# A change to a kernel

A Trainium2 kernel in raw Bass. Each change is traced through the code before it is run; then its result is given, and at the end why.

## The inputs

From the reference program:

~~~python
kernel_name = 'mk_lm_tower_d1_tok_ids768_r4_c0c599'
~~~

The reference program's inputs, by name, type and shape:

~~~text
x: int32 [16, 128]
L0_tok_word_table: float32 [50257, 192]
L0_tok_pos_table: float32 [128, 192]
L0_tok_gamma: float32 [192]
L0_tok_beta: float32 [192]
L0_attn_xpos: int32 [4, 256]
L0_attn_ln1_w: float32 [192]
L0_attn_ln1_b: float32 [192]
L0_attn_qkv1_w: float32 [576, 192]
L0_attn_qkv2_w: float32 [576, 192]
L0_attn_proj_w: float32 [192, 192]
L0_attn_proj_b: float32 [192]
L0_attn_rms_w: float32 [192]
L0_attn_lam1: float32 [1, 12, 1, 1]
L0_attn_lam2: float32 [1, 12, 1, 1]
L0_attn_ln2_w: float32 [192]
L0_attn_ln2_b: float32 [192]
L0_attn_fc1_w: float32 [768, 192]
L0_attn_fc1_b: float32 [768]
L0_attn_fc2_w: float32 [192, 768]
L0_attn_fc2_b: float32 [192]
L0_ffn_Wg: float32 [192, 8]
L0_ffn_W1: float32 [8, 192, 1024]
L0_ffn_W2: float32 [8, 512, 192]
~~~

## The kernel

This version passes the check below. Parts that the changes do not touch are left out, as marked.

~~~python
from contextlib import ExitStack
import numpy as np
import concourse.bass as bass
from concourse import mybir
ALU = mybir.AluOpType
ACT = mybir.ActivationFunctionType
AX = mybir.AxisListType
F32 = mybir.dt.float32
BF16 = mybir.dt.bfloat16
I32 = mybir.dt.int32
U32 = mybir.dt.uint32
ds = bass.ds
P = 128
B, S, V, D = 16, 128, 12564, 192
KH = D // 2
NH, HD = 12, 16
NHS = 2 * NH
G = 4
NG = B // G
GT = G * P
MLP = 4 * D
MT = MLP // P
FQK = 2 * NHS * HD
QT = FQK // P
PARTS = 3
E, TOPK, HF = 8, 2, 512
N = B * S
CAP = int(1.2 * N / E)
EROWS = 640
ECAP = TOPK * CAP
SLOT_ROWS = E * EROWS
ZERO_ROW = SLOT_ROWS
DROP_ROW = SLOT_ROWS + P
XROWS = DROP_ROW + TOPK * N
YROWS = SLOT_ROWS + P
ST = 5
LN_EPS, RMS_EPS, LAMBDA_INIT = 1e-5, 1e-6, 0.1
Q_SLOTS = (0, 1, 2, 0, 0, 1)
K_SLOTS = (0, 1, 0, 1, 2, 0)
KS = len(Q_SLOTS) * HD
KM = KS + PARTS
class Inputs:
    def __init__(self, ap):
        self.ids = ap["ids"]
        self.table = ap["table"]
        self.pos = ap["pos"]
        self.gamma = ap["gamma"]
        self.beta = ap["beta"]
        self.ln1 = ap["ln1"]
        self.ln2 = ap["ln2"]
        self.wqk = ap["wqk"]
        self.wv = ap["wv"]
        self.proj = ap["proj"]
        self.projb = ap["projb"]
        self.rmsw = ap["rmsw"]
        self.lam1 = ap["lam1"]
        self.lam2 = ap["lam2"]
        self.fc1 = ap["fc1"]
        self.fc1b = ap["fc1b"]
        self.fc2 = ap["fc2"]
        self.fc2b = ap["fc2b"]
        self.wg = ap["wg"]
        self.w1 = ap["w1"]
        self.w2 = ap["w2"]
class Scratch:
    def __init__(self, nc):
        self.qk = nc.dram_tensor("qk_parts", (2, PARTS, HD, NHS, N), BF16, kind="Internal").ap()
        self.xbuf = nc.dram_tensor("slots_in", (XROWS, D), F32, kind="Internal").ap()
        self.ybuf = nc.dram_tensor("slots_out", (YROWS, D), F32, kind="Internal").ap()
class Resident:
    def __init__(self, sb):
        self.h0 = sb("h0", [P, B, D])
        self.x1 = sb("x1", [P, B, D])
        self.v = sb("v", [P, B, D])
        self.o = sb("o", [P, B, D])
        self.xg = sb("xg", [P, B, D])
        self.logits = sb("logits", [P, B, E])
        self.gate = sb("gate", [P, TOPK, B])
        self.fetch = sb("fetch", [P, TOPK, B], I32)
        self.ident = sb("ident", [P, P])
# ... lines 81 to 87 stand in the diff
        self.wproj = sb("wproj", [KH, 2, D])
        self.wfc1 = sb("wfc1", [KH, 2, MLP])
        self.wfc2 = sb("wfc2", [P, MT, D])
        self.wg = sb("wg", [KH, 2, E])
        self.rmsw = sb("rmsw", [KH, 2])
        self.ln2 = sb("ln2", [KH, 2, 2])
        self.fc1b = sb("fc1b", [P, MT])
def credit(engine, *sems):
    for sem in sems:
        engine.nop().then_inc(sem, 1)
class Steps:
    def __init__(self, engine, sem, start=0):
        self.engine, self.sem, self.start, self.n = engine, sem, start, 0
    def mark(self, instruction):
        instruction.then_inc(self.sem, 1)
        self.n += 1
    def settle(self):
        self.engine.wait_ge(self.sem, self.start + self.n)
def over_tiles(row, n):
    return row.unsqueeze(1).broadcast_to([P, n, D])
def moments(dve, steps, stats, mean, var, t):
    me, mo = stats[:, :, 1], stats[:, :, 4]
    n = stats.shape[1]
    a, b, c = t[:, 0, 0:n], t[:, 1, 0:n], t[:, 2, 0:n]
    dve.tensor_tensor(a, me, mo, ALU.subtract)
    dve.tensor_tensor(b, me, mo, ALU.add)
    steps.mark(dve.tensor_tensor(c, stats[:, :, 2], stats[:, :, 5], ALU.add))
    steps.settle()
    dve.tensor_scalar(mean, b, 0.5, None, ALU.mult)
    steps.mark(dve.scalar_tensor_tensor(out=a, in0=a, scalar=0.25, in1=a, op0=ALU.mult, op1=ALU.mult))
# ... lines 118 to 123 stand in the diff
        ids = sb("ids", [P, B], I32)
        emb, normed = m.o, m.xg
        pos = sb("pos", [P, D])
        gamma = sb("gamma", [P, D])
        beta = sb("beta", [P, D])
        lam = sb("lam", [P, 2, NH])
        ln1 = sb("ln1", [KH, 2, 2])
# ... lines 131 to 196 stand in the diff
            pool.wait_ge(ids_in, 16)
            for b in range(B):
                pool.indirect_dma_start(
# ... lines 200 to 209 stand in the diff
                    steps.mark(pool.affine_select(out=m.ident[:], in_=m.ident[:], compare_op=ALU.not_equal, fill=1.0,
                                                  base=0, pattern=[[-1, P]], channel_multiplier=1))
                    pool.affine_select(out=m.before[:], in_=m.ones[:], compare_op=ALU.is_gt, fill=0.0,
                                       base=0, pattern=[[1, P]], channel_multiplier=-1)
# ... lines 214 to 263 stand in the diff
                for k in range(2):
# ... lines 265 to 335 stand in the diff
            pe.wait_ge(w_in, 16 * 3)
            def turn(g):
                pe.wait_ge(normed_ready, g + 1)
                if g:
                    pe.wait_ge(hT_ready, g)
                for k in range(2):
                    for t in range(G):
                        last = pe.transpose(psT[0:KH, k, t * P:(t + 1) * P],
                                            normed[:, g * G + t, k * KH:(k + 1) * KH], m.ident[:])
                last.then_inc(turned, 1)
            turn(0)
            for g in range(NG):
# ... lines 348 to 361 stand in the diff
                    for t in range(2 * i, 2 * i + 2):
                        for k in range(2):
# ... lines 364 to 369 stand in the diff
PAIR_LOADS = len(runs(Q_SLOTS)) + len(runs(K_SLOTS))
def load_pair(engine, scratch, qs, ks, stacked, pair, par, half):
    H = slice(half * NHS // 2, (half + 1) * NHS // 2)
    for side, (dst, slots) in enumerate(((qs, Q_SLOTS), (ks, K_SLOTS))):
        for slot, part, n in runs(slots):
            src = scratch.qk[side, part:part + n].rearrange("c r h t -> (c r) h t")
            engine.dma_start(dst[slot * HD:(slot + n) * HD, par, H, :],
                             src[:, H, ds(pair * 2 * P, 2 * P)]).then_inc(stacked[par][half], 16)
def attention_phase(nc, m, scratch, qs, ks, stacked):
    R = NH // 2
    HH = NHS // 2
    with ExitStack() as ctx:
        sb = lambda n, s, d=F32: ctx.enter_context(nc.sbuf_tensor(n, s, d))
        ps = lambda n, s, d=F32: ctx.enter_context(nc.psum_tensor(n, s, d))
        sem = lambda n: ctx.enter_context(nc.semaphore(n))
        ex = sb("ex", [P, 6, 512])
        vcur = sb("vcur", [P, 2, NH, 32])
        nmax = sb("nmax", [P, 2, HH])
        nrest = sb("nrest", [P, 2, HH])
        mparts = sb("mparts", [P, 2, 2 * PARTS, HH], BF16)
        mT = sb("mT", [PARTS * HH, 2, P], BF16)
        oT = sb("oTB", [P, 3, 2 * P])
        rs = sb("rs", [P, 6, 4])
        o1 = sb("o1", [P, 3, 4, HD])
        o2 = sb("o2", [P, 3, 4, HD])
        psS = ps("psS", [P, 2, 4, P])
        psE = ps("psE", [P, 2, 4, P])
        psO = ps("psO", [P, 4, 256])
        psR = ps("psR", [P, 8, P])
        psM = [psO[0:2 * PARTS * HH, 3, i * P // 2:(i + 1) * P // 2].bitcast(BF16) for i in range(2)]
        max_in = [[sem(f"max_in{i}_{j}") for j in range(2)] for i in range(4)]
        sums_set, zeros_set, v_cur = sem("sums_set"), sem("zeros_setB"), sem("v_cur")
        s_ready, s_max, m_split, m_turned, mT_ready = (sem(x) for x in ("s_ready", "s_max", "m_split", "m_turned", "mT_ready"))
        st_ready, exp_ready, pv_ready, oT_ready, o_turned, o_normed = (
            sem(x) for x in ("st_ready", "exp_ready", "pv_ready", "oT_ready", "o_turned", "o_normed"))
        dve_step = sem("dve_stepB")
        block = ctx.enter_context(nc.Block())
        DM, DN = 2 * 3, 3
        TURNS = B // 4
        def rows(engine, step):
            for c in range(4):
                step(c, 0, c)
            with engine.Fori(1, TURNS - 1) as i:
                for c in range(4):
                    step(4 * i + c, i, c)
            for c in range(4):
                step(B - 4 + c, TURNS - 1, c)
        def exists(b):
            return not isinstance(b, int) or 0 <= b < B
        def passed(engine, signal, value):
            if not isinstance(value, int) or value > 0:
                engine.wait_ge(signal, value)
        @block.sync
        def _(sp):
            def maxima(b, i, c, half):
                sp.wait_ge(mT_ready, 2 * b + half + 1)
                for t in range(PARTS):
                    sp.dma_start(qs[KS + t:KS + t + 1, c // 2, half * HH:(half + 1) * HH, (c % 2) * P:(c % 2 + 1) * P],
                                 mT[t * HH:(t + 1) * HH, half, :]).then_inc(max_in[c][half], 16)
            for half in range(2):
                maxima(0, 0, 0, half)
            def step(b, i, c):
                for half in range(2):
                    if exists(b + 1):
                        maxima(b + 1, i, (c + 1) % 4, half)
                    if c % 2 == 1 and (not isinstance(i, int) or i < TURNS - 1):
                        sp.wait_ge(st_ready, R * b + (half + 1) * R // 2)
                        load_pair(sp, scratch, qs, ks, stacked, 2 * i + c // 2 + 2, c // 2, half)
            rows(sp, step)
        @block.gpsimd
        def _(pool):
            pool.memset(vcur[:], 1.0).then_inc(sums_set, 1)
            pool.wait_ge(sums_set, 1)
            pool.memset(mparts[:, :, PARTS:, :], 0.0).then_inc(zeros_set, 1)
            pool.wait_ge(zeros_set, 1)
# ... lines 445 to 454 left out
        def _(pe):
            def scores(b, c, r):
                par, T = c // 2, slice((c % 2) * P, (c % 2 + 1) * P)
                passed(pe, s_max, b * R + r - 1)
                for x in range(4):
                    h = 4 * r + x
                    last = pe.matmul(psS[:, r % 2, x, :], qs[0:KS, par, h, T], ks[0:KS, par, h, T],
# ... lines 462 to 491 left out
            def step(b, i, c):
                par, T = c // 2, slice((c % 2) * P, (c % 2 + 1) * P)
                for r in range(R):
                    passed(pe, exp_ready, R * b + r - 1)
                    if r % (R // 2) == 0:
                        pe.wait_ge(max_in[c][r // (R // 2)], 16 * PARTS * (i + 1))
                    for x in range(4):
                        h = 4 * r + x
                        last = pe.matmul(psE[:, r % 2, x, :], ks[0:KM, par, h, T], qs[0:KM, par, h, T],
# ... lines 501 to 522 left out
            pe.wait_ge(zeros_set, 1)
# ... lines 524 to 534 left out
        def _(act):
            def turn_maxima(b, i, c, half):
                act.wait_ge(m_turned, 2 * b + 2 + half + 1)
                act.wait_ge(max_in[c][half], 16 * PARTS * (i + 1))
                nc.scalar.activation(mT[:, half, :], psM[half][0:PARTS * HH, :], ACT.Copy).then_inc(mT_ready, 1)
            def keep(b, bank):
                act.wait_ge(pv_ready, 2 * b + 1 + bank)
                H = slice(0, 2) if bank == 0 else slice(2, 3)
                if bank == 0:
                    passed(act, o_turned, b)
                nc.scalar.activation(oT[:, H, :], psO[:, H, :], ACT.Copy).then_inc(oT_ready, 1)
            def step(b, i, c):
                for r in range(R):
# ... lines 548 to 550 left out
                    nc.scalar.activation(ex[:, r, :].rearrange("p (x q) -> p x q", x=4), psE[:, r % 2], ACT.Exp,
                                         scale=HD ** -0.5).then_inc(exp_ready, 1)
# ... lines 553 to 557 left out
            for half in range(2):
                act.wait_ge(m_turned, half + 1)
                nc.scalar.activation(mT[:, half, :], psM[half][0:PARTS * HH, :], ACT.Copy).then_inc(mT_ready, 1)
# ... lines 561 to 563 left out
        def _(dve):
            def maximum(b, r, st):
# ... lines 566 to 577 left out
                st.settle()
                st.mark(dve.tensor_tensor(w, n, mparts[:, half, 0, :], ALU.subtract))
                st.settle()
                st.mark(dve.tensor_copy(mparts[:, half, 1, :], w))
                st.settle()
                dve.tensor_tensor(mparts[:, half, 2, :], w, mparts[:, half, 1, :], ALU.subtract).then_inc(m_split, 1)
            def norm(b, st):
                dve.wait_ge(o_turned, b + 1)
                o = psR[:, 0:6, :].rearrange("p (g s) (h w) -> p g s h w", s=2, h=4)
                r4 = rs[:].rearrange("p (g s) h -> p g s h", s=2)
                st.mark(dve.reciprocal(rs[:], psR[:, 0:6, :].rearrange("p x (h w) -> p x h w", h=4)[:, :, :, HD]))
                st.settle()
                st.mark(dve.tensor_tensor(r4[:, :, 1, :], r4[:, :, 1, :], m.nlam[:].rearrange("p (g h) -> p g h", g=3), ALU.mult))
                st.settle()
                wide = lambda s: r4[:, :, s, :].unsqueeze(3).broadcast_to([P, 3, 4, HD])
                dve.tensor_tensor(o1[:], o[:, :, 0, :, 0:HD], wide(0), ALU.mult)
                st.mark(dve.tensor_tensor(o2[:], o[:, :, 1, :, 0:HD], wide(1), ALU.mult))
                st.settle()
                dve.tensor_tensor(m.o[:, ds(b, 1), :].rearrange("p o d -> p (o d)"),
                                  o1[:].rearrange("p g h d -> p (g h d)"),
                                  o2[:].rearrange("p g h d -> p (g h d)"), ALU.add).then_inc(o_normed, 1)
# ... lines 599 to 615 left out
def mlp_phase(nc, m):
    with ExitStack() as ctx:
        sb = lambda n, s, d=F32: ctx.enter_context(nc.sbuf_tensor(n, s, d))
        ps = lambda n, s, d=F32: ctx.enter_context(nc.psum_tensor(n, s, d))
        sem = lambda n: ctx.enter_context(nc.semaphore(n))
        staged = sb("staged", [P, 2, G, D])
        fT = sb("fT", [KH, 2, 2, GT])
        gT = sb("gT", [P, 2, MT, GT])
        stats = sb("statsC", [P, B, 6])
        small = sb("smallC", [P, 3, B])
        mv = sb("mvC", [P, 4, B])
        mean, var, std, rr = (mv[:, i, :] for i in range(4))
# ... lines 628 to 631 left out
        var_ready, std_ready, staged_ready, turned, fT_ready, y_ready, y_kept, rows_ready = (
            sem(x) for x in ("var_ready", "std_ready", "staged_ready", "turnedC", "fT_ready", "y_ready", "y_kept", "rows_ready"))
        g_ready, gelu_ready, pool_step, dve_step, l_ready = (sem(x) for x in ("g_ready", "gelu_ready", "pool_stepC", "dve_stepC", "l_ready"))
        block = ctx.enter_context(nc.Block())
        ROUNDS = [(s, g) for s in range(3) for g in range(NG)]
        @block.vector
        def _(dve):
            st = Steps(dve, dve_step)
            n = 0
            for s in range(3):
                src = (m.o, m.x1, m.h0)[s]
                if s:
                    pass
                for b in range(B):
                    if s and b % G == 0:
                        dve.wait_ge(rows_ready, NG * (s - 1) + b // G + 1)
                    last = dve.bn_stats(stats[:, b, :], src[:, b, :])
                st.mark(last)
                st.settle()
                last = moments(dve, st, stats[:], mean, var, small)
                if s == 0:
                    st.mark(last)
                    st.mark(dve.tensor_tensor(std, mean, mean, ALU.mult))
                    st.settle()
                    last = dve.tensor_tensor(var, var, std, ALU.add)
                last.then_inc(var_ready, 1)
                dve.wait_ge(std_ready, s + 1)
                st.mark(dve.reciprocal(rr, std))
                st.settle()
                def stage(g):
                    k = NG * s + g
                    if k >= 2:
                        dve.wait_ge(turned, k - 1)
                    for t in range(G):
                        b = g * G + t
                        if s == 0:
                            last = dve.tensor_scalar(staged[:, k % 2, t, :], src[:, b, :], rr[:, b:b + 1], None, ALU.mult)
                        else:
                            dst = staged[:, k % 2, t, :] if s == 1 else m.xg[:, b, :]
                            last = dve.tensor_scalar(dst, src[:, b, :], mean[:, b:b + 1], rr[:, b:b + 1],
                                                     ALU.subtract, ALU.mult)
                    last.then_inc(staged_ready, 1)
                stage(0)
                for g in range(NG):
                    if g + 1 < NG:
# ... lines 677 to 679 left out
                    for i in range(2):
                        dve.wait_ge(y_ready, n + 1)
                        b = g * G + 2 * i
                        x = m.x1[:, b:b + 2, :]
                        dst = x if s == 0 else m.o[:, b:b + 2, :]
                        dve.tensor_tensor(dst, psY[:, i, 0:2 * D].rearrange("p (b d) -> p b d", b=2), x,
                                          ALU.add).then_inc(y_kept, 1)
# ... lines 687 to 690 left out
        def _(pool):
            st = Steps(pool, pool_step)
            for g in range(NG):
                x = m.x1[:, g * G:(g + 1) * G, :]
                pool.wait_ge(y_kept, 2 * (g + 1))
                pool.tensor_tensor(x, x, over_tiles(m.projb[:], G), ALU.add).then_inc(rows_ready, 1)
            for g in range(NG):
                h, y = m.h0[:, g * G:(g + 1) * G, :], m.o[:, g * G:(g + 1) * G, :]
                st.mark(pool.tensor_tensor(h, h, over_tiles(m.fc2b[:], G), ALU.add))
                st.settle()
                pool.wait_ge(y_kept, 2 * NG + 2 * (g + 1))
                pool.tensor_tensor(h, h, y, ALU.add).then_inc(rows_ready, 1)
        @block.scalar
        def _(act):
            for s in range(3):
                act.wait_ge(var_ready, s + 1)
                nc.scalar.activation(std, var, ACT.Sqrt, bias=m.eps[:, 1:2] if s == 0 else m.eps[:, 0:1]).then_inc(std_ready, 1)
                for g in range(NG):
                    k = NG * s + g
                    act.wait_ge(turned, k + 1)
                    if k >= 2:
                        act.wait_ge(y_ready, 2 * (k - 1) if k - 2 < 2 * NG else 4 * NG + k - 2 * NG - 1)
                    for h in range(2):
                        src, dst = psT[0:KH, h, :], fT[:, k % 2, h, :]
                        if s == 0:
                            last = nc.scalar.activation(dst, src, ACT.Identity, scale=m.rmsw[:, h:h + 1])
                        elif s == 1:
                            last = nc.scalar.activation(dst, src, ACT.Identity, bias=m.ln2[:, 1, h:h + 1], scale=m.ln2[:, 0, h:h + 1])
                        else:
                            last = nc.scalar.activation(dst, src, ACT.Identity)
                    last.then_inc(fT_ready, 1)
                    if s == 1:
                        for j in range(MT):
                            n = g * MT + j
                            act.wait_ge(g_ready, n + 1)
                            if j == 0 and g >= 2:
                                act.wait_ge(y_ready, 2 * NG + 2 * (g - 1))
                            nc.scalar.activation(gT[:, g % 2, j, :], psG[:, n % 3, :], ACT.Gelu,
                                                 bias=m.fc1b[:, j:j + 1]).then_inc(gelu_ready, 1)
        @block.tensor
        def _(pe):
            def turn(k):
                s, g = ROUNDS[k]
                pe.wait_ge(staged_ready, k + 1)
                if k:
                    pe.wait_ge(fT_ready, k)
                for h in range(2):
                    for t in range(G):
                        src = staged[:, k % 2, t, :] if s < 2 else m.xg[:, g * G + t, :]
                        last = pe.transpose(psT[0:KH, h, t * P:(t + 1) * P], src[:, h * KH:(h + 1) * KH], m.ident[:])
                last.then_inc(turned, 1)
            n = 0
            turn(0)
            for k, (s, g) in enumerate(ROUNDS):
                pe.wait_ge(fT_ready, k + 1)
                if s == 1:
                    for j in range(MT):
                        q = g * MT + j
                        if q >= 3:
                            pe.wait_ge(gelu_ready, q - 2)
                        for h in range(2):
                            last = pe.matmul(psG[:, q % 3, :], m.wfc1[:, h, j * P:(j + 1) * P], fT[:, k % 2, h, :],
                                             start=(h == 0), stop=(h == 1))
                        last.then_inc(g_ready, 1)
                if g + 1 < NG:
                    turn(k + 1)
                if s == 2:
                    for t in range(G):
                        b = g * G + t
                        for h in range(2):
                            last = pe.matmul(psL[:, b * E:(b + 1) * E], fT[:, k % 2, h, t * P:(t + 1) * P], m.wg[:, h, :],
                                             start=(h == 0), stop=(h == 1))
                    last.then_inc(y_ready, 1)
                    if g == NG - 1:
                        pe.wait_ge(y_ready, 4 * NG + NG)
                        pe.nop().then_inc(l_ready, 1)
                    continue
                if s == 1:
                    pe.wait_ge(gelu_ready, MT * (g + 1))
                for i in range(2):
                    if n >= 2:
                        pe.wait_ge(y_kept, n - 1)
                    for t in range(2 * i, 2 * i + 2):
                        out = psY[:, i, (t % 2) * D:(t % 2 + 1) * D]
                        T = slice(t * P, (t + 1) * P)
                        if s == 0:
                            for h in range(2):
                                last = pe.matmul(out, fT[:, k % 2, h, T], m.wproj[:, h, :], start=(h == 0), stop=(h == 1))
                        else:
                            for j in range(MT):
                                last = pe.matmul(out, gT[:, g % 2, j, T], m.wfc2[:, j, :], start=(j == 0), stop=(j == MT - 1))
                    last.then_inc(y_ready, 1)
                    n += 1
                if g == NG - 1:
                    turn(k + 1)
def route_phase(nc, m, scratch):
    with ExitStack() as ctx:
        sb = lambda n, s, d=F32: ctx.enter_context(nc.sbuf_tensor(n, s, d))
        sem = lambda n: ctx.enter_context(nc.semaphore(n))
# ... lines 790 to 805 left out
        psC = ctx.enter_context(nc.psum_tensor("psC", [P, TOPK, B, E], F32))
        lane_set, hot_ready, counted, gap_ready, exp_ready, send_ready, sent = (
            sem(x) for x in ("lane_set", "hot_ready", "counted", "gap_ready", "exp_readyD", "send_ready", "sent"))
        dve_step = sem("dve_stepD")
        block = ctx.enter_context(nc.Block())
        @block.gpsimd
        def _(pool):
# ... lines 813 to 819 left out
            for k in range(TOPK):
                for b in range(B):
                    pool.indirect_dma_start(
                        out=scratch.xbuf, out_offset=bass.IndirectOffsetOnAxis(ap=send[:, k, b:b + 1], axis=0),
# ... lines 824 to 838 left out
        def _(dve):
# ... lines 840 to 843 left out
            st.settle()
# ... lines 845 to 847 left out
            st.settle()
# ... lines 849 to 851 left out
            st.mark(dve.tensor_tensor(den[:], best[:, :, 1], best[:, :, 0], ALU.subtract))
            st.settle()
# ... lines 854 to 859 left out
            st.settle()
            dve.tensor_copy(hotb[:], hot[:]).then_inc(hot_ready, 1)
            dve.wait_ge(exp_ready, 1)
            st.mark(dve.tensor_scalar(den[:], e1[:], 1.0, None, ALU.add))
            st.settle()
            st.mark(dve.reciprocal(m.gate[:, 0, :], den[:]))
            st.settle()
            st.mark(dve.tensor_tensor(m.gate[:, 1, :], m.gate[:, 0, :], e1[:], ALU.mult))
# ... lines 868 to 885 left out
            dve.tensor_tensor(send[:], t1[:], gone[:], ALU.add).then_inc(send_ready, 1)
            dve.tensor_scalar(m.fetch[:], alt[:], float(ZERO_ROW), None, ALU.add)
def expert_phase(nc, io, m, scratch):
    with ExitStack() as ctx:
        sb = lambda n, s, d=F32: ctx.enter_context(nc.sbuf_tensor(n, s, d))
        ps = lambda n, s, d=F32: ctx.enter_context(nc.psum_tensor(n, s, d))
        sem = lambda n: ctx.enter_context(nc.semaphore(n))
# ... lines 893 to 902 left out
        w_in = [sem(f"w_inE{i}") for i in range(2)]
        rows_in = [sem(f"rows_in{i}") for i in range(2)]
        y_out = [sem(f"y_out{i}") for i in range(2)]
        turned, xT_ready, up_ready, silu_ready, act_ready, down_ready, y_kept = (
            sem(x) for x in ("turnedE", "xT_ready", "up_ready", "silu_ready", "act_ready", "down_ready", "y_keptE"))
        act_zeroed, y_free = sem("act_zeroed"), sem("y_free")
# ... lines 909 to 916 left out
        def _(sp):
            def load(e, c):
                sp.dma_start(rows[:, c], scratch.xbuf[ds(e * EROWS, EROWS), :].rearrange("(t p) d -> p t d", p=P)).then_inc(rows_in[c], 16)
                sp.dma_start(w1[:, c], io.w1[ds(e * D, D), :].rearrange("(k p) n -> p k n", k=2)).then_inc(w_in[c], 16)
                sp.dma_start(w2[:, c], io.w2[ds(e * HF, HF), :].rearrange("(k p) n -> p k n", k=HT)).then_inc(w_in[c], 16)
# ... lines 922 to 938 left out
        def _(pe):
            def step(e, c, i):
# ... lines 941 to 946 left out
                pe.wait_ge(w_in[c], 32 * (i + 1))
                pe.wait_ge(xT_ready, ST * (e + 1) + 1)
                for u in range(UPS):
                    j, k = u // TOPK, u % TOPK
                    T = slice(k * CAP, (k + 1) * CAP)
# ... lines 952 to 968 left out
        def _(act):
            def step(e, c, i):
# ... lines 971 to 975 left out
                for t in range(ST):
                    act.wait_ge(down_ready, ST * e + t + 1)
                    nc.scalar.activation(y[:, c, t, :], psY[:, t % 2, 0:D], ACT.Copy).then_inc(y_kept, 1)
# ... lines 979 to 984 left out
        def _(dve):
            def step(e, c, i):
# ... lines 987 to 990 left out
                for u in range(UPS):
                    j, k = u // TOPK, u % TOPK
                    dve.wait_ge(silu_ready, UPS * e + u + 1)
                    dve.tensor_tensor(act_[:, c, j, k * CAP:(k + 1) * CAP], psU[:, 2 * (u % 2), 0:CAP], silu[:, u % 2, :],
                                      ALU.mult).then_inc(act_ready, 1)
            credit(dve, xT_ready, act_ready)
            loop(dve, step)
def combine_phase(nc, m, scratch, out):
    with ExitStack() as ctx:
        sem = lambda n: ctx.enter_context(nc.semaphore(n))
        back = ctx.enter_context(nc.sbuf_tensor("back", [P, TOPK, B, D], F32))
        fetched = [sem(f"fetched{b}") for b in range(B)]
        first, done, stored = sem("first"), sem("done"), sem("stored")
# ... lines 1004 to 1012 left out
        def _(dve):
            for b in range(B):
                dve.wait_ge(fetched[b], 16 * TOPK)
                h = m.h0[:, b, :]
                dve.scalar_tensor_tensor(out=h, in0=back[:, 0, b, :], scalar=m.gate[:, 0, b:b + 1], in1=h,
                                         op0=ALU.mult, op1=ALU.add).then_inc(first, 1)
                dve.wait_ge(first, b + 1)
                dve.scalar_tensor_tensor(out=h, in0=back[:, 1, b, :], scalar=m.gate[:, 1, b:b + 1], in1=h,
                                         op0=ALU.mult, op1=ALU.add).then_inc(done, 1)
        @block.sync
        def _(sp):
            for g in range(NG):
                sp.wait_ge(done, G * (g + 1))
                T = slice(g * G, (g + 1) * G)
                sp.dma_start(out[T].rearrange("b p d -> p b d"), m.h0[:, T, :]).then_inc(stored, 16)
            sp.wait_ge(stored, 16 * NG)
def build(nc, io, out):
    scratch = Scratch(nc)
    with ExitStack() as ctx:
        def sb(n, s, d=F32):
            return ctx.enter_context(nc.sbuf_tensor(n, s, d))
        m = Resident(sb)
        with nc.sbuf_tensor("qs", [P, 2, NHS, 2 * P], BF16) as qs, nc.sbuf_tensor("ks", [P, 2, NHS, 2 * P], BF16) as ks:
            stacked = [[ctx.enter_context(nc.semaphore(f"stacked{i}_{j}")) for j in range(2)] for i in range(2)]
# ... lines 1037 to 1042 left out
def kernel(**inputs):
# ... lines 1044 to 1061 left out
    arrays, io = {}, {}
    for name, x in laid.items():
        x = np.ascontiguousarray(x)
        arrays[f"in_{name}"] = x
        io[name] = nc.dram_tensor(f"in_{name}", x.shape, mybir.dt.from_np(x.dtype), kind="ExternalInput").ap()
# ... lines 1067 to 1070 left out
~~~

## The check

Each version is built for the chip and then run in the instruction-level simulator with its race detector on. The run must end, and the outputs must be finite and agree with the reference within bounds. A version can fail by a data race, a semaphore race, a deadlock, NaN or inf, wrong values, a read of memory that it has not written, or a refusal by the build. The simulator fills memory that was never written with NaN and refuses most reads of bytes that still belong to an earlier tile. The race detector takes semaphore waits and drains, with what follows from them, as order. Queue order serves between TensorE's matmuls and transposes, except in the row-tile case below; on another engine it does not order a compute instruction's write after an earlier compute instruction's read, whatever the distance. It also counts as data races, when nothing orders them, two engines on one PSUM bank and 32-partition quadrant, reads included; two matmuls from different row tiles of one tiling mode into one bank and quadrant; and two Pool instructions in which different Q7 cores both read or both write the same 16 partitions, the cores being counted from each operand's start partition. A wait on an engine's compute instruction covers its earlier compute instructions. Most reads of SBUF or PSUM bytes last written under another tensor's name are refused, padding included.

## Change 1, to the kernel above

~~~diff
--- before.py
+++ after.py
@@ -81,7 +81,7 @@
         self.identb = sb("identb", [P, P], BF16)
         self.ones = sb("ones", [P, P], BF16)
         self.before = sb("before", [P, P], BF16)
-        self.eps = sb("eps", [P, 2])
+        self.eps = sb("eps", [P, 3])
         self.nlam = sb("nlam", [P, NH])
         self.projb = sb("projb", [P, D])
         self.fc2b = sb("fc2b", [P, D])
@@ -118,6 +118,7 @@
     steps.settle()
     return dve.scalar_tensor_tensor(out=var, in0=c, scalar=1.0 / D, in1=a, op0=ALU.mult, op1=ALU.add)
 def project_phase(nc, io, m, scratch, qs, ks, stacked):
+    NB, NQ = 3, 4
     with ExitStack() as ctx:
         sb = lambda n, s, d=F32: ctx.enter_context(nc.sbuf_tensor(n, s, d))
         sem = lambda n: ctx.enter_context(nc.semaphore(n))
@@ -131,66 +132,71 @@
         wqk = sb("wqk", [KH, 2, FQK])
         wv = sb("wv", [KH, 2, D])
         hT = sb("hT", [KH, 2, 2, GT])
-        parts = sb("parts", [P, 2, PARTS, GT], BF16)
-        rest = sb("rest", [P, 2, GT])
+        parts = sb("parts", [P, NB, PARTS, GT], BF16)
+        rest = sb("rest", [P, NB, GT])
         stats = sb("statsA", [P, B, 6])
         small = sb("smallA", [P, 3, B])
         mv = sb("mvA", [P, 10, B])
         zeros = sb("zeros", [P, D * 8])
-        mean0, var0, std0, r0, mean1, var1, std1, r1, v2, r2 = (mv[:, i, :] for i in range(10))
+        mean0, var0, std0, r0, mean1, var1 = (mv[:, i, :] for i in range(6))
+        stds, rs = mv[:, 6:8, :], mv[:, 8:10, :]
         psT = ctx.enter_context(nc.psum_tensor("psTA", [P, 2, 512], F32))
-        psq = ctx.enter_context(nc.psum_tensor("psq", [P, 3, 512], F32))
+        psq = ctx.enter_context(nc.psum_tensor("psq", [P, NQ, 512], F32))
         psv = ctx.enter_context(nc.psum_tensor("psv", [P, 2, 512], F32))
-        ids_in, small_in, pos_in, w_in, rest_in = (sem(x) for x in ("ids_in", "small_in", "pos_in", "w_in", "rest_in"))
+        ids_in, pos_in, row_in, lam_in, w_in, rest_in = (sem(x) for x in ("ids_in", "pos_in", "row_in", "lam_in", "w_in", "rest_in"))
         gathered = [sem(f"gathered{g}") for g in range(NG)]
         zeros_out = sem("zeros_out")
-        zeros_set, const_set, const_step = sem("zeros_set"), sem("const_set"), sem("const_step")
-        emb_ready, var0_ready, std0_ready, n0_ready = (sem(x) for x in ("emb_ready", "var0_ready", "std0_ready", "n0_ready"))
-        scaled, h0_ready, var1_ready, std1_ready, v2_ready, std2_ready, normed_ready = (
-            sem(x) for x in ("scaled", "h0_ready", "var1_ready", "std1_ready", "v2_ready", "std2_ready", "normed_ready"))
+        zeros_set, const_set, const_step, ones_set, ones_copied = (
+            sem(x) for x in ("zeros_set", "const_set", "const_step", "ones_set", "ones_copied"))
+        emb_ready, var0_ready, std0_ready = (sem(x) for x in ("emb_ready", "var0_ready", "std0_ready"))
+        var1_ready, stds_ready, normed_ready, x1_ready = (sem(x) for x in ("var1_ready", "stds_ready", "normed_ready", "x1_ready"))
         turned, hT_ready, qk_ready, v_ready, v_kept = (sem(x) for x in ("turned", "hT_ready", "qk_ready", "v_ready", "v_kept"))
         hi_ready, rest_ready, mid_ready, lo_ready = (sem(x) for x in ("hi_ready", "rest_ready", "mid_ready", "lo_ready"))
-        parts_out = [sem(f"parts_out{i}") for i in range(2)]
+        parts_out = [sem(f"parts_out{i}") for i in range(NB)]
         dve_step = sem("dve_stepA")
         block = ctx.enter_context(nc.Block())
         @block.sync
         def _(sp):
             sp.dma_start(ids[:], io.ids).then_inc(ids_in, 16)
             sp.dma_start(pos[:], io.pos).then_inc(pos_in, 16)
-            for dst, src in ((gamma, io.gamma), (beta, io.beta), (m.projb, io.projb), (m.fc2b, io.fc2b)):
-                sp.dma_start(dst[:], src.partition_broadcast(P)).then_inc(small_in, 16)
-            sp.dma_start(lam[:, 0, :], io.lam1.partition_broadcast(P)).then_inc(small_in, 16)
-            sp.dma_start(lam[:, 1, :], io.lam2.partition_broadcast(P)).then_inc(small_in, 16)
+            for dst, src in ((gamma, io.gamma), (beta, io.beta)):
+                sp.dma_start(dst[:], src.partition_broadcast(P)).then_inc(row_in, 16)
             sp.dma_start(ln1[:], io.ln1).then_inc(w_in, 16)
             for dst, src in ((wqk, io.wqk), (wv, io.wv)):
                 sp.dma_start(dst[:], src.rearrange("(k p) n -> p k n", k=2)).then_inc(w_in, 16)
-            for dst, src in ((m.wproj, io.proj), (m.wfc1, io.fc1), (m.wg, io.wg)):
-                sp.dma_start(dst[:], src.rearrange("(k p) n -> p k n", k=2)).then_inc(rest_in, 16)
-            sp.dma_start(m.wfc2[:], io.fc2.rearrange("(k p) n -> p k n", k=MT)).then_inc(rest_in, 16)
-            for dst, src in ((m.rmsw, io.rmsw), (m.ln2, io.ln2), (m.fc1b, io.fc1b)):
-                sp.dma_start(dst[:], src).then_inc(rest_in, 16)
-            sp.wait_ge(zeros_set, 1)
-            flat = scratch.xbuf[0:SLOT_ROWS, :].rearrange("(c p r) d -> c p (r d)", p=P, r=8)
-            for c in range(SLOT_ROWS // (8 * P)):
-                sp.dma_start(flat[c], zeros[:]).then_inc(zeros_out, 16)
-            sp.dma_start(scratch.ybuf[ZERO_ROW:ZERO_ROW + P, :], zeros[:, 0:D]).then_inc(zeros_out, 16)
+            def later():
+                sp.dma_start(lam[:, 0, :], io.lam1.partition_broadcast(P)).then_inc(lam_in, 16)
+                sp.dma_start(lam[:, 1, :], io.lam2.partition_broadcast(P)).then_inc(lam_in, 16)
+                for dst, src in ((m.projb, io.projb), (m.fc2b, io.fc2b)):
+                    sp.dma_start(dst[:], src.partition_broadcast(P)).then_inc(rest_in, 16)
+                for dst, src in ((m.wproj, io.proj), (m.wfc1, io.fc1), (m.wg, io.wg)):
+                    sp.dma_start(dst[:], src.rearrange("(k p) n -> p k n", k=2)).then_inc(rest_in, 16)
+                sp.dma_start(m.wfc2[:], io.fc2.rearrange("(k p) n -> p k n", k=MT)).then_inc(rest_in, 16)
+                for dst, src in ((m.rmsw, io.rmsw), (m.ln2, io.ln2), (m.fc1b, io.fc1b)):
+                    sp.dma_start(dst[:], src).then_inc(rest_in, 16)
+                sp.wait_ge(zeros_set, 1)
+                flat = scratch.xbuf[0:SLOT_ROWS, :].rearrange("(c p r) d -> c p (r d)", p=P, r=8)
+                for c in range(SLOT_ROWS // (8 * P)):
+                    sp.dma_start(flat[c], zeros[:]).then_inc(zeros_out, 16)
+                sp.dma_start(scratch.ybuf[ZERO_ROW:ZERO_ROW + P, :], zeros[:, 0:D]).then_inc(zeros_out, 16)
             for n in range(NG * QT):
                 g, j = n // QT, n % QT
                 sp.wait_ge(lo_ready, n + 1)
                 rows = scratch.qk[j // (QT // 2)].rearrange("c r h t -> (r h) c t")
                 dst = rows[(j % (QT // 2)) * P:(j % (QT // 2) + 1) * P, :, g * GT:(g + 1) * GT]
-                sp.dma_start(dst, parts[:, n % 2]).then_inc(parts_out[n % 2], 16)
-                if n == QT + 1:
-                    for i in range(2):
-                        sp.wait_ge(parts_out[i], 16 * (QT // 2 + 1))
+                sp.dma_start(dst, parts[:, n % NB]).then_inc(parts_out[n % NB], 16)
+                if n == 1:
+                    later()
+                if n == 2 * QT:
+                    for i in range(NB):
+                        sp.wait_ge(parts_out[i], 16 * len(range(i, n + 1, NB)))
                     for pair in range(2):
                         for half in range(2):
                             load_pair(sp, scratch, qs, ks, stacked, pair, pair, half)
-            for i in range(2):
-                sp.wait_ge(parts_out[i], 16 * NG * QT // 2)
+            for i in range(NB):
+                sp.wait_ge(parts_out[i], 16 * len(range(i, NG * QT, NB)))
             sp.wait_ge(zeros_out, 16 * (SLOT_ROWS // (8 * P) + 1))
-            sp.wait_ge(rest_in, 16 * 7)
-            sp.wait_ge(small_in, 16 * 6)
+            sp.wait_ge(rest_in, 16 * 9)
         @block.gpsimd
         def _(pool):
             steps = Steps(pool, const_step)
@@ -200,10 +206,10 @@
                     out=emb[:, b, :], out_offset=None, in_=io.table,
                     in_offset=bass.IndirectOffsetOnAxis(ap=ids[:, b:b + 1], axis=0),
                 ).then_inc(gathered[b // G], 16)
-                if b == 0:
-                    pool.memset(zeros[:], 0.0).then_inc(zeros_set, 1)
+                if b == G - 1:
                     pool.memset(m.eps[:, 0:1], LN_EPS)
                     pool.memset(m.eps[:, 1:2], RMS_EPS)
+                    pool.memset(m.eps[:, 2:3], LN_EPS ** 2)
                     pool.memset(m.ident[:], 0.0)
                     steps.mark(pool.memset(m.ones[:], 1.0))
                     steps.settle()
@@ -214,50 +220,50 @@
                     steps.settle()
                     pool.tensor_copy(m.identb[:], m.ident[:]).then_inc(const_set, 1)
             pool.wait_ge(pos_in, 16)
-            pool.wait_ge(small_in, 16 * 6)
             def add_pos(g):
                 e = emb[:, g * G:(g + 1) * G, :]
                 pool.wait_ge(gathered[g], 16 * G)
                 pool.tensor_tensor(e, e, over_tiles(pos[:], G), ALU.add).then_inc(emb_ready, 1)
-            def affine(g):
-                h = m.h0[:, g * G:(g + 1) * G, :]
-                pool.wait_ge(n0_ready, g + 1)
-                pool.tensor_tensor(h, h, over_tiles(gamma[:], G), ALU.mult).then_inc(scaled, 1)
-                pool.wait_ge(scaled, g + 1)
-                pool.tensor_tensor(h, h, over_tiles(beta[:], G), ALU.add).then_inc(h0_ready, 1)
+            def outer_norm(g):
+                pool.wait_ge(normed_ready, g + 1)
+                for b in range(g * G, (g + 1) * G):
+                    pool.tensor_scalar(m.x1[:, b, :], m.h0[:, b, :], mean1[:, b:b + 1], rs[:, 0, b:b + 1],
+                                       ALU.subtract, ALU.mult).then_inc(x1_ready, 1)
             def low_part(n):
                 pool.wait_ge(mid_ready, n + 1)
-                pool.tensor_tensor(parts[:, n % 2, 2, :], rest[:, n % 2, :], parts[:, n % 2, 1, :],
+                pool.tensor_tensor(parts[:, n % NB, 2, :], rest[:, n % NB, :], parts[:, n % NB, 1, :],
                                    ALU.subtract).then_inc(lo_ready, 1)
-            add_pos(0)
-            affine(0)
+            add_pos(1)
+            pool.memset(zeros[:], 0.0).then_inc(zeros_set, 1)
             for g in range(NG):
-                if g + 1 < NG:
-                    add_pos(g + 1)
-                    affine(g + 1)
                 for j in range(QT):
                     low_part(g * QT + j)
+                    if j == 1 and g + 2 < NG:
+                        add_pos(g + 2)
+                    if j == 3:
+                        outer_norm(g)
         @block.scalar
         def _(act):
             act.wait_ge(const_set, 1)
-            def roots(g):
+            def root0(g):
                 T = slice(g * G, (g + 1) * G)
                 act.wait_ge(var0_ready, g + 1)
                 nc.scalar.activation(std0[:, T], var0[:, T], ACT.Sqrt, bias=m.eps[:, 0:1]).then_inc(std0_ready, 1)
+            def root1(g):
+                T = slice(g * G, (g + 1) * G)
                 act.wait_ge(var1_ready, g + 1)
-                nc.scalar.activation(std1[:, T], var1[:, T], ACT.Sqrt, bias=m.eps[:, 0:1]).then_inc(std1_ready, 1)
-                act.wait_ge(v2_ready, g + 1)
-                nc.scalar.activation(r2[:, T], v2[:, T], ACT.Sqrt, bias=m.eps[:, 0:1]).then_inc(std2_ready, 1)
-            def split(n):
+                nc.scalar.activation(stds[:, 0, T], var1[:, T], ACT.Sqrt, bias=m.eps[:, 0:1])
+                nc.scalar.activation(stds[:, 1, T], var1[:, T], ACT.Sqrt, bias=m.eps[:, 2:3],
+                                     scale=1.0 + LN_EPS).then_inc(stds_ready, 1)
+            def high(n):
                 act.wait_ge(qk_ready, n + 1)
-                if n >= 2:
-                    act.wait_ge(parts_out[n % 2], 16 * (n // 2))
-                nc.scalar.activation(parts[:, n % 2, 0, :], psq[:, n % 3, :], ACT.Copy).then_inc(hi_ready, 1)
+                if n >= NB:
+                    act.wait_ge(parts_out[n % NB], 16 * (n // NB))
+                nc.scalar.activation(parts[:, n % NB, 0, :], psq[:, n % NQ, :], ACT.Copy).then_inc(hi_ready, 1)
+            def middle(n):
                 act.wait_ge(rest_ready, n + 1)
-                nc.scalar.activation(parts[:, n % 2, 1, :], rest[:, n % 2, :], ACT.Copy).then_inc(mid_ready, 1)
-            roots(0)
-            act.wait_ge(w_in, 16 * 3)
-            for g in range(NG):
+                nc.scalar.activation(parts[:, n % NB, 1, :], rest[:, n % NB, :], ACT.Copy).then_inc(mid_ready, 1)
+            def features(g):
                 act.wait_ge(turned, g + 1)
                 if g >= 2:
                     act.wait_ge(v_ready, 2 * (g - 1))
@@ -265,71 +271,96 @@
                     last = nc.scalar.activation(hT[:, g % 2, k, :], psT[0:KH, k, :], ACT.Identity,
                                                 bias=ln1[:, 1, k:k + 1], scale=ln1[:, 0, k:k + 1])
                 last.then_inc(hT_ready, 1)
+            def keep_v(g, i):
+                act.wait_ge(v_ready, 2 * g + i + 1)
+                b = g * G + 2 * i
+                nc.scalar.activation(m.v[:, b:b + 2, :], psv[:, i, 0:2 * D].rearrange("p (b d) -> p b d", b=2),
+                                     ACT.Copy).then_inc(v_kept, 1)
+            act.wait_ge(ones_set, 1)
+            nc.scalar.activation(ks[KS:P, 1], ks[KS:P, 0], ACT.Copy).then_inc(ones_copied, 1)
+            root0(0)
+            root1(0)
+            act.wait_ge(w_in, 16 * 3)
+            features(0)
+            for g in range(NG):
+                for j in range(QT + 1):
+                    if j < QT:
+                        high(g * QT + j)
+                    if j:
+                        middle(g * QT + j - 1)
+                    if j == 2 and g + 1 < NG:
+                        root0(g + 1)
                 if g + 1 < NG:
-                    roots(g + 1)
-                for j in range(QT):
-                    split(g * QT + j)
+                    root1(g + 1)
+                keep_v(g, 0)
+                if g + 1 < NG:
+                    features(g + 1)
+                keep_v(g, 1)
         @block.vector
         def _(dve):
             st = Steps(dve, dve_step)
-            def norms(g):
-                T = slice(g * G, (g + 1) * G)
-                tiles = range(g * G, (g + 1) * G)
-                dve.wait_ge(emb_ready, g + 1)
+            def stats0(g, T, tiles):
+                if g:
+                    dve.wait_ge(emb_ready, g)
                 for b in tiles:
                     last = dve.bn_stats(stats[:, b, :], emb[:, b, :])
                 st.mark(last)
                 st.settle()
+            def moments0(g, T, tiles):
                 moments(dve, st, stats[:, T, :], mean0[:, T], var0[:, T], small).then_inc(var0_ready, 1)
+            def scale0(g, T, tiles):
                 dve.wait_ge(std0_ready, g + 1)
                 st.mark(dve.reciprocal(r0[:, T], std0[:, T]))
-                st.settle()
                 for b in tiles:
-                    last = dve.tensor_scalar(m.h0[:, b, :], emb[:, b, :], mean0[:, b:b + 1], r0[:, b:b + 1],
-                                             ALU.subtract, ALU.mult)
-                last.then_inc(n0_ready, 1)
-                dve.wait_ge(h0_ready, g + 1)
+                    last = dve.scalar_tensor_tensor(out=m.h0[:, b, :], in0=emb[:, b, :], scalar=mean0[:, b:b + 1],
+                                                    in1=gamma[:], op0=ALU.subtract, op1=ALU.mult)
+                st.mark(last)
+                st.settle()
+            def shift0(g, T, tiles):
+                for b in tiles:
+                    last = dve.scalar_tensor_tensor(out=m.h0[:, b, :], in0=m.h0[:, b, :], scalar=r0[:, b:b + 1],
+                                                    in1=beta[:], op0=ALU.mult, op1=ALU.add)
+                st.mark(last)
+                st.settle()
+            def stats1(g, T, tiles):
                 for b in tiles:
                     last = dve.bn_stats(stats[:, b, :], m.h0[:, b, :])
                 st.mark(last)
                 st.settle()
                 moments(dve, st, stats[:, T, :], mean1[:, T], var1[:, T], small).then_inc(var1_ready, 1)
-                dve.wait_ge(std1_ready, g + 1)
-                st.mark(dve.reciprocal(r1[:, T], std1[:, T]))
-                st.settle()
-                st.mark(dve.tensor_tensor(v2[:, T], var1[:, T], r1[:, T], ALU.mult))
-                st.settle()
-                dve.tensor_tensor(v2[:, T], v2[:, T], r1[:, T], ALU.mult).then_inc(v2_ready, 1)
+            def norm1(g, T, tiles):
+                dve.wait_ge(stds_ready, g + 1)
+                st.mark(dve.reciprocal(rs[:, :, T], stds[:, :, T]))
+                st.settle()
                 for b in tiles:
-                    last = dve.tensor_scalar(m.x1[:, b, :], m.h0[:, b, :], mean1[:, b:b + 1], r1[:, b:b + 1],
+                    last = dve.tensor_scalar(normed[:, b, :], m.h0[:, b, :], mean1[:, b:b + 1], rs[:, 1, b:b + 1],
                                              ALU.subtract, ALU.mult)
-                st.mark(last)
-                dve.wait_ge(std2_ready, g + 1)
-                st.mark(dve.reciprocal(v2[:, T], r2[:, T]))
-                st.settle()
-                for b in tiles:
-                    last = dve.tensor_scalar(normed[:, b, :], m.x1[:, b, :], v2[:, b:b + 1], None, ALU.mult)
                 last.then_inc(normed_ready, 1)
-            dve.memset(ks[KS:P, :, :, :], 1.0)
-            dve.wait_ge(small_in, 16 * 6)
-            st.mark(dve.tensor_tensor(m.nlam[:], lam[:, 1, :], lam[:, 0, :], ALU.subtract))
-            st.settle()
-            st.mark(dve.tensor_scalar(m.nlam[:], m.nlam[:], -LAMBDA_INIT, None, ALU.add))
-            norms(0)
+            NORMS = (stats0, moments0, scale0, shift0, stats1, norm1)
+            def norms(g, k):
+                NORMS[k](g, slice(g * G, (g + 1) * G), range(g * G, (g + 1) * G))
+            dve.memset(ks[KS:P, 0, :, :], 1.0).then_inc(ones_set, 1)
+            dve.wait_ge(pos_in, 16)
+            dve.wait_ge(gathered[0], 16 * G)
+            st.mark(dve.tensor_tensor(emb[:, 0:G, :], emb[:, 0:G, :], over_tiles(pos[:], G), ALU.add))
+            st.settle()
+            dve.wait_ge(row_in, 16 * 2)
+            for k in range(len(NORMS)):
+                norms(0, k)
             for g in range(NG):
-                if g + 1 < NG:
-                    norms(g + 1)
                 for j in range(QT):
                     n = g * QT + j
                     dve.wait_ge(hi_ready, n + 1)
-                    if n >= 2:
-                        dve.wait_ge(lo_ready, n - 1)
-                    dve.tensor_tensor(rest[:, n % 2, :], psq[:, n % 3, :], parts[:, n % 2, 0, :],
+                    if n >= NB:
+                        dve.wait_ge(lo_ready, n - NB + 1)
+                    dve.tensor_tensor(rest[:, n % NB, :], psq[:, n % NQ, :], parts[:, n % NB, 0, :],
                                       ALU.subtract).then_inc(rest_ready, 1)
-                for i in range(2):
-                    dve.wait_ge(v_ready, 2 * g + i + 1)
-                    b = g * G + 2 * i
-                    dve.tensor_copy(m.v[:, b:b + 2, :], psv[:, i, 0:2 * D].rearrange("p (b d) -> p b d", b=2)).then_inc(v_kept, 1)
+                    if g + 1 < NG:
+                        norms(g + 1, j)
+            dve.wait_ge(lam_in, 16 * 2)
+            st.mark(dve.tensor_tensor(m.nlam[:], lam[:, 1, :], lam[:, 0, :], ALU.subtract))
+            st.settle()
+            dve.tensor_scalar(m.nlam[:], m.nlam[:], -LAMBDA_INIT, None, ALU.add)
         @block.tensor
         def _(pe):
             pe.wait_ge(const_set, 1)
@@ -348,14 +379,12 @@
                 pe.wait_ge(hT_ready, g + 1)
                 for j in range(QT):
                     n = g * QT + j
-                    if n >= 3:
-                        pe.wait_ge(rest_ready, n - 2)
+                    if n >= NQ:
+                        pe.wait_ge(rest_ready, n - NQ + 1)
                     for k in range(2):
-                        last = pe.matmul(psq[:, n % 3, :], wqk[:, k, j * P:(j + 1) * P], hT[:, g % 2, k, :],
+                        last = pe.matmul(psq[:, n % NQ, :], wqk[:, k, j * P:(j + 1) * P], hT[:, g % 2, k, :],
                                          start=(k == 0), stop=(k == 1))
                     last.then_inc(qk_ready, 1)
-                if g + 1 < NG:
-                    turn(g + 1)
                 for i in range(2):
                     if g:
                         pe.wait_ge(v_kept, 2 * (g - 1) + i + 1)
@@ -364,6 +393,8 @@
                             last = pe.matmul(psv[:, i, (t % 2) * D:(t % 2 + 1) * D], hT[:, g % 2, k, t * P:(t + 1) * P],
                                              wv[:, k, :], start=(k == 0), stop=(k == 1))
                     last.then_inc(v_ready, 1)
+                    if i == 0 and g + 1 < NG:
+                        turn(g + 1)
 def runs(slots):
     cut = [j for j in range(len(slots)) if j == 0 or slots[j] != slots[j - 1] + 1] + [len(slots)]
     return [(a, slots[a], b - a) for a, b in zip(cut[:-1], cut[1:])]
~~~

### Trace

1. Hunks in order.
- `eps` grows to three columns.
- `NB, NQ = 3, 4`: `parts` and `rest` get 3 slots, `psq` 4 banks.
- `mv` rows 6:8 become `stds` and rows 8:10 `rs`. Semaphores are renamed, and `parts_out` has 3.
- SP: `row_in` (2 loads), `lam_in` (2), `rest_in` (9). A late group of loads and zero-fills is issued after n = 1. The first `load_pair` moves to n = 12.
- Pool: constants are set at b = 3. `eps[:, 2:3]` is new, the zeros memset moves, `affine` goes, and `outer_norm` writes `x1`.
- ACT: `root0`, `root1`, `high`/`middle` skewed by one, `keep_v`, and a copy of the `ks` ones.
- DVE: the norms are cut into six steps, one per j. Position add for group 0 and `nlam` at the end.
- PE: `psq` modulus 4, and `turn(g+1)` between the two V halves.

2. Space. PSUM: `psT` 2 + `psq` 4 + `psv` 2 = 8 banks, exactly the 16 KiB per partition that the Trainium skill's PSUM page gives. Each slot of 512 fp32 is one bank. SBUF grows by 3 KiB (`parts`) and 2 KiB (`rest`). Resident tensors sum to about 77.5 KB, `qs`/`ks` to 49,152 bytes and this phase to about 41 KB: roughly 168 KB against 208 KiB. It fits.

3. SP counts. `rest_in`: projb and fc2b 2, wproj, wfc1 and wg 3, wfc2 1, then rmsw, ln2 and fc1b 3: 9, and the wait is `16 * 9`. `zeros_out` is 5 + 1, as before. Gamma and beta make `row_in` 32, lam makes `lam_in` 32, and DVE waits for both totals. QT = 768/128 = 6, so n runs 0..23. At n = 12 the waits are 5, 4 and 4 DMAs (0,3,6,9,12; 1,4,7,10; 2,5,8,11), all already issued. Pairs 0 and 1 are tokens 0..511, which are group 0, n < 6, so every byte loaded has landed. The final waits are 8 each.

4. Can two DMAs on one `parts_out` be in flight and fill each other's count? `high(3)` waits `parts_out[0] >= 16`, and DMA 3 needs `lo_ready` 4, which follows `high(3)`. `high(12)` waits 64, DMAs 0, 3, 6 and 9. The same slot never has two outstanding, so the partial-count hazard of the skill's DMA page does not arise.

5. Slots. `high(n)` overwrites `parts[n % 3, 0]` after DMA n−3. `middle(n)` and `low_part(n)` follow it through `rest_ready` and `mid_ready`. DVE overwrites `rest[n % 3]` after `lo_ready >= n - 2`, so low part n−3 has read it, and `mid_ready` before that shows that middle n−3 read it. PE reuses `psq[n % 4]` after `rest_ready >= n - 3`: at n = 4 the value 1, item 0. That subtraction followed `hi_ready`, so both readers are done. ACT reading bank (n+1)%4 while DVE reads n%4 is no collision. All closed.

6. DVE norms, group 0. `gathered[0] >= 64` and `pos_in` precede the position add, which is marked and settled before `bn_stats`. `moments` settles after its three reads of `stats`. The mean is issued before the marked square, and line 118 settles, so `mean0` is covered. In `scale0`, `emb` minus `mean0` times `gamma` is written to `h0`, with the reciprocal marked beside it; one settle covers `r0` and `h0`. `shift0` multiplies by `r0`, adds `beta` and settles. `(x − mean)·gamma·r + beta` is unchanged mathematically.

7. Does the second `moments` overwrite `small` while the first one's last instruction still reads it? `scale0` settles on a later DVE instruction, so that read is finished. After the second `moments`, `stds_ready` follows `var1_ready`, and the settle in `norm1` follows too. Rewriting `stats` in `stats1` is covered the same way. Closed.

8. Fused norm. `x1 = (h − μ)/√(v+ε)` has variance v/(v+ε). A second norm gives (h − μ)/√(v + ε(v+ε)) = (h − μ)/√(v(1+ε) + ε²). `scale=1.0 + LN_EPS` with bias `eps[:, 2:3]` = ε² is that, since the skill's ScalarE page states `func(scale * in + bias)`. `rs[:, 1]` serves `normed`, `rs[:, 0]` serves `x1`. The bias is written before `const_set`, which ACT waits for first.

9. Pool `outer_norm(g)` waits `normed_ready >= g + 1`, after the reciprocal, `mean1` and `h0` of that group. DVE later writes other columns only. `x1_ready` has no waiter, but nothing in this block reads `x1`. For g = 3 the following `low_part` increments reach SP's waits, covering it. Operands are SBUF fp32 with [P,1] scalars, each core on its own partitions; no PSUM.

10. `emb_ready`: `add_pos(1)`, (2), (3) give 1, 2, 3; `stats0(g)` waits g. `add_pos(2)` is issued in Pool's group 0 after low part 1, and `add_pos(3)` in group 1. DVE needs them at j = 0 of groups 1 and 2.

11. Deadlock, group g. ACT j = 2: `high(6g+2)`, `middle(6g+1)`, `root0(g+1)`, which needs `moments0` at DVE j = 1, and that needs only `hi` 6g+1. DVE j = 2 needs `hi` 6g+2, issued before `root0`, then waits `std0_ready`: it is served. DVE j = 5 subtracts 6g+5, then waits `stds_ready`. ACT finishes `middle(6g+5)` from that subtraction, then `root1(g+1)` after `stats1` at j = 4. Pool's j = 3 wait concerns `normed` of group g, already done. No cycle.

12. Tail. PE: V half 0, `turn(g+1)`, V half 1. ACT: `keep_v(g,0)`, `features(g+1)`, `keep_v(g,1)`. `turn` needs `normed_ready` g+2 from DVE j = 5, independent of V. `features(2)` waits `v_ready` 2, the last reader of `hT[0]`. PE half 1 of group g waits `v_kept` 2g, done in the previous group. `psT` is rewritten after `hT_ready` g+1. For g = 3 no turn or features run. Closed.

13. `ks` ones: DVE sets rows 96..127 of pair slot 0, ACT copies them to slot 1 after `ones_set`. `load_pair` writes only rows 0..95. `ones_copied` has no waiter, but later ACT increments (`hi_ready`) are waited for by DVE, covering it. The operand starts at partition 96 with 32 rows.

14. Early and late stragglers. `zeros` is set before Pool's first low part, so SP's wait in `later()` at n = 1 cannot block. `nlam` is last on DVE without an increment, as is `keep_v(3,1)` on ACT without a waiter; both are read only in later blocks. How a block ends is not printed, though the untouched `m.fetch` write, DVE's unincremented last instruction in `route_phase`, relies on the same boundary.

15. Weighing. No fault was found. The riskiest new access is `psq` under four banks with ACT one item ahead, closed by `pe.wait_ge(rest_ready, n - NQ + 1)`; the next is the ACT/DVE handshake at j = 2 and j = 5, closed in step 11. Forecast: the version passes.

Verdict before the run: it passes the check (chance of passing: 88 in 100).

### Result

The version passed the check.

## Why change 1 passed

A near version failed with a semaphore race:

~~~text
SemaphoreRace: Pool (I-222) increments semaphore 120:emb_ready from 1 to 2 and is not ordered after DVE (I-477)'s wait for it >= 1, which can be met by DVE (I-474) (incremented it to 1) and also by this update: on hardware the wait may pass after either.
~~~

From that version to this one:

~~~diff
--- before.py
+++ after.py
@@ -301,5 +301,6 @@
             st = Steps(dve, dve_step)
             def stats0(g, T, tiles):
-                dve.wait_ge(emb_ready, g + 1)
+                if g:
+                    dve.wait_ge(emb_ready, g)
                 for b in tiles:
                     last = dve.bn_stats(stats[:, b, :], emb[:, b, :])
@@ -342,5 +343,6 @@
             dve.wait_ge(pos_in, 16)
             dve.wait_ge(gathered[0], 16 * G)
-            dve.tensor_tensor(emb[:, 0:G, :], emb[:, 0:G, :], over_tiles(pos[:], G), ALU.add).then_inc(emb_ready, 1)
+            st.mark(dve.tensor_tensor(emb[:, 0:G, :], emb[:, 0:G, :], over_tiles(pos[:], G), ALU.add))
+            st.settle()
             dve.wait_ge(row_in, 16 * 2)
             for k in range(len(NORMS)):
~~~

The place most easily broken is the position add for group 0, which moved from Pool to DVE while `add_pos(1)` to `add_pos(3)` stayed on Pool. In the near version DVE's add also ended in `.then_inc(emb_ready, 1)`, and `stats0` waited for `g + 1`. Two engines then raised one counter, and Pool's `add_pos(1)` waited only for `pos_in` and `gathered[1]`, not for DVE.

The message shows this: DVE (I-474) brings `emb_ready` to 1, DVE (I-477) waits for >= 1, and Pool (I-222) raises it with nothing ordering it after that wait or after I-474's increment. I-222 is likely the add in `add_pos(1)`. The wait could then be met by Pool's increment alone, which says nothing about DVE's own add. That rule comes from the message and the check.

The passing version uses `st.mark(...)` and `st.settle()` on `dve_step`, which in the printed lines only DVE's `Steps` raises. `emb_ready` now has one incrementing engine, giving 1, 2, 3, and `if g:` with `dve.wait_ge(emb_ready, g)` matches those values. The settle must stay: the skill's VectorE page says the DRAIN does not make a same-engine read after write safe. Whether the near version would return stale data on a chip was not run.

The trace in hindsight. Steps 6 and 10 decided it: the add is "marked and settled before `bn_stats`", and `emb_ready` gets 1, 2, 3 from Pool against waits for g. Step 15 ranked the `psq` rotation and the ACT/DVE handshake as riskiest, while the near run broke on `emb_ready`.

Step 11 has false words: "that needs only `hi` 6g+1". DVE at that point has also waited for `emb_ready` >= g+1 in `stats0`, and, for g >= 1, for `lo_ready` >= 6g-1. Both come from Pool work that does not depend on the awaited `root0`, so "No cycle" stands.

Step 14 leaned on the left-out block ending for `nlam` and `keep_v(3,1)`; the pass settles that for the check, as it does steps 5 and 12.

To carry over. When one group's share of a step moves to another engine, check that its completion does not join a counter that the old engine still raises without being ordered after that completion or after the wait that counts it. If it does, move it to a semaphore that the old engine does not raise, such as `dve_step` here, and recount the remaining waits.
